# A change to a kernel

A Trainium2 kernel in raw Bass. Each change is traced through the code before it is run; then its result is given, and at the end why.

## The inputs

From the reference program:

~~~python
kernel_name = 'mk_metaformer_d1_conv_nchw256_r2_3d605d'
~~~

The reference program's inputs, by name, type and shape:

~~~text
x: float32 [16, 128, 32, 32]
L0_conv_m1_Win: float32 [2048, 1024]
L0_conv_m1_convw: float32 [1024, 1, 4]
L0_conv_m1_convb: float32 [1024]
L0_conv_m1_Wx: float32 [68, 1024]
L0_conv_m1_Wdt: float32 [1024, 64]
L0_conv_m1_bdt: float32 [1024]
L0_conv_m1_Alog: float32 [1024, 2]
L0_conv_m1_D: float32 [1024]
L0_conv_m1_Wout: float32 [1024, 1024]
L0_conv_m2_Win: float32 [2048, 1024]
L0_conv_m2_convw: float32 [1024, 1, 4]
L0_conv_m2_convb: float32 [1024]
L0_conv_m2_Wx: float32 [68, 1024]
L0_conv_m2_Wdt: float32 [1024, 64]
L0_conv_m2_bdt: float32 [1024]
L0_conv_m2_Alog: float32 [1024, 2]
L0_conv_m2_D: float32 [1024]
L0_conv_m2_Wout: float32 [1024, 1024]
L0_conv_ln1_g: float32 [1024]
L0_conv_ln1_b: float32 [1024]
L0_conv_ln2_g: float32 [1024]
L0_conv_ln2_b: float32 [1024]
L0_conv_W_mid: float32 [128, 128]
L0_conv_W_spa: float32 [1024, 1024]
L0_conv_b_spa: float32 [1024]
L0_conv_W_res: float32 [128, 128]
L0_ffn_W_gat: float32 [128, 16]
L0_ffn_att_src: float32 [4, 4]
L0_ffn_att_dst: float32 [4, 4]
L0_ffn_b_gat: float32 [16]
L0_ffn_ln_gamma: float32 [16]
L0_ffn_ln_beta: float32 [16]
L0_ffn_W1: float32 [4, 128, 256]
L0_ffn_b1: float32 [4, 256]
L0_ffn_W2: float32 [4, 256, 128]
L0_ffn_b2: float32 [4, 128]
L0_ffn_edge_index: int32 [2, 524288]
~~~

## The kernel

This version passes the check below. Parts that the changes do not touch are left out, as marked.

~~~python
from contextlib import ExitStack
import concourse.bass as bass
from concourse import mybir
ALU = mybir.AluOpType
ACT = mybir.ActivationFunctionType
AX = mybir.AxisListType
F32 = mybir.dt.float32
BF16 = mybir.dt.bfloat16
I32 = mybir.dt.int32
P = 128
LOG_P = 7
B, C, S = 16, 128, 1024
# ... lines 13 to 21 left out
NE = 524288
BINS = M // P
HEADS, EXP = 4, 4
# ... lines 25 to 33 left out
LAST_KEY = 0x60000000
KEY_LAST = 14
# ... lines 36 to 38 left out
FR = 64
LOG_FR = 6
LOG_2FR = 7
FD = 48
# ... lines 43 to 48 left out
SUMS = HEADS * (EXP + 1)
OUTS = SUMS + HEADS
class Chain:
    def __init__(self, eng, sem, base=0):
        self.eng, self.sem, self.base, self.n = eng, sem, base, 0
    def mark(self, ins):
        self.n += 1
        ins.then_inc(self.sem, 1)
        return self.n
    def wait(self, mark):
        self.eng.wait_ge(self.sem, self.base + mark)
    def __call__(self, ins, wait_apart=None):
        self.n += 1
        ins.then_inc(self.sem, 1)
        if wait_apart:
            wait_apart(self.eng, (self.sem, self.base + self.n))
        else:
            self.eng.wait_ge(self.sem, self.base + self.n)
    def end(self, per):
        assert self.n == per, (self.n, per)
def sort_plan():
    plan = []
    for k in range(1, LOG_E + 1):
        if k >= LOG_F:
            plan.append((FLIP, LOG_F - 1, k - LOG_F))
        if k > LOG_F:
            plan.append((TURN, LOG_F - 1, 0))
            plan += [(UP, LOG_F - 1, b) for b in range(k - LOG_F - 1, -1, -1)]
            plan += [(UP, LOG_F - 1 if b < LOG_F - 1 else b - 1, b) for b in range(LOG_F - 1, LOG_P - 1, -1)]
            plan.append((TURN, LOG_F - 1, 0))
        for b in range((LOG_P if k > LOG_F else k) - 1, -1, -1):
# ... lines 80 to 97 left out
PRE_TICKS = (2,) * 4 + (4, 5) * 6
EARLY_TICKS = (4,) * 15
TICKS = 3
PACKETS = 7
# ... lines 102 to 108 stand in the diff
AHEAD = 8
RES = 8
CH = QW // P
def image_end(n):
    return KC * (n // 4) + OUT_AT + (KC * (n % 4) + KC - 1) // UNITS
def sort_places(plan):
    stages, groups = {}, {}
    tick, turn, last = 0, 0, None
# ... lines 117 to 121 left out
    for n, (kind, _, _) in enumerate(plan):
        if kind == TURN:
            t, q = last
            first = PACKETS * (t + 1) + TURN_LAG[min(q, TICKS - 1)]
            for g in range(KF // QW):
                groups[divmod(first + g, PACKETS)] = (turn, g)
            turn += 1
# ... lines 129 to 140 left out
def program(nc, a, stop=99):
# ... lines 142 to 144 left out
    def sem(name):
        return ctx.enter_context(nc.semaphore(name))
# ... lines 147 to 149 left out
    with ctx:
        stage = ctx.enter_context(ExitStack())
        def sb(name, shape, dt, where=None):
            return (where or ctx).enter_context(nc.sbuf_tensor(name, shape, dt))
        def ps(name, shape, dt, where=None):
            return (where or ctx).enter_context(nc.psum_tensor(name, shape, dt))
        sorted_d, first_d, len_d, sums_d, r_d, sz_d, xt_d, v_d, tab_d = (
            scr[k] for k in ("sorted", "first", "len", "sums", "r", "sz", "xt", "v", "tab"))
        s_passed = sem("s_passed")
        def wait_apart(eng, *waits):
            for sem_, n in waits:
                eng.wait_ge(sem_, n)
            eng.sem_inc(s_passed, 1)
        ident = sb("ident", [P, P], F32)
        eps5 = sb("eps5", [P, 1], F32)
        eps6 = sb("eps6", [P, 1], F32)
        places = sb("places", [P, 4], F32)
        row_pos, b_pos, end_at = (places[:, n:n + 1] for n in range(3))
# ... lines 168 to 173 stand in the diff
        tokens = tok_t[:].rearrange("p b n -> p (b n)")
        x2_d = scr["x2"]
        s_const = sem("s_const")
        x_in = a["x"].rearrange("b c h w -> b c (h w)")
        plan = sort_plan()
        stages, groups = sort_places(plan)
        turns = [n for n, step in enumerate(plan) if step[0] == TURN]
        done_at = [0]
        for kind, _, _ in plan:
            done_at.append(done_at[-1] + {UP: 4, BOTH: 4, FLIP: 2, TURN: 0}[kind])
        def keys_in(n):
            return sum(1 for kind, _, _ in plan[:n] if kind != FLIP) % 2
        def half_done(n, half):
            kind, s, _ = plan[n - 1]
            return done_at[n - 1] + (done_at[n] - done_at[n - 1]) // 2 * (half + 1) if s == LOG_F - 1 else done_at[n]
        with ExitStack() as st, nc.Block() as block:
            w = [{k: a[f"m{m}_{k}"] for k in ("WinT", "convw", "convb", "WxT", "WdtT", "bdt", "Alog", "D", "WoutT")}
# ... lines 191 to 220 left out
            part_i = sb("part_i", [P, 1], I32, st)
            gray_i = sb("gray_i", [P, 1], I32, st)
            bit_i = sb("bit_i", [P, 8], I32, st)
# ... lines 224 to 226 left out
            row_i = sb("row_i", [P, 3], I32, st)
# ... lines 228 to 242 left out
            raw = [act[:, 2].rearrange("p k n -> p (k n)").bitcast(I32),
                   xT[:, 1].rearrange("p k n -> p (k n)").bitcast(I32)]
# ... lines 245 to 327 left out
            firsts_at = {(e, (1, 2, 4, 2)[n % 4]): n for n, e in enumerate(ends)}
            roots_at = {(e + (n % 4 == 2), (1, 2, 0, 2)[n % 4]): n for n, e in enumerate(ends)}
            seconds_at = {(e + (n % 4 > 0), (3, 0, 2, 0)[n % 4]): n for n, e in enumerate(ends)}
            mids_at = {(e + 1 + (n % 4 == 2), (3, 6, 3, 6)[n % 4]): n for n, e in enumerate(ends[:B])}
            outs_at = {e + 1 + (n % 4 == 2): n for n, e in enumerate(ends)}
            rests_at = {e - (n % 4 != 2): n for n, e in enumerate(ends) if n >= B}
# ... lines 334 to 338 left out
            pad = spare[0:1, 4 * P:5 * P].bitcast(I32)
# ... lines 340 to 353 left out
            def _(sp):
# ... lines 355 to 378 left out
                def load_ln(m):
                    for to, name in ((ln_g, "g"), (ln_b, "b")):
                        sp.dma_start(to, a[f"ln{m + 1}_{name}"].rearrange("(o n) -> o n", o=1).partition_broadcast(P)
# ... lines 382 to 389 left out
                def store_rows(b):
                    if 0 <= b < B:
                        sp.wait_ge(s_row, b + 1)
                        with nc.allow_non_contiguous_dma(reason="a row of the table to a node"):
# ... lines 394 to 442 left out
                for t in range(STEPS):
# ... lines 444 to 496 left out
                    if t == SEARCH - 1:
# ... lines 498 to 500 left out
                        sp.dma_start(sorted_d[0:NE, :].rearrange("(p c) o -> p (c o)", p=P),
                                     last_keys.bitcast(I32)).then_inc(s_stored, 16)
                        sp.wait_ge(s_const, 3)
                        for n in range(PADS):
                            sp.dma_start(sorted_d[NE + n * P:NE + (n + 1) * P, :].rearrange("(o c) x -> o (c x)", o=1),
# ... lines 506 to 520 left out
                    if t == TOK_AT - 2:
# ... lines 522 to 526 left out
                        for n, name in enumerate(("att_src", "att_dst")):
# ... lines 528 to 534 left out
            def _(g):
# ... lines 536 to 540 left out
                g.iota(part_i[:], pattern=[[0, 1]], base=0, channel_multiplier=1)
                g.wait_ge(s_const, 1)
                g.affine_select(out=ident[:], in_=ident[:], compare_op=ALU.not_equal, fill=1.0, base=0,
                                pattern=[[-1, P]], channel_multiplier=1).then_inc(s_const, 1)
# ... lines 545 to 548 left out
                for x in range(3):
                    if x == 2:
                        g.wait_ge(s_rowi, 2)
                    g.indirect_dma_start(row_of[x].bitcast(I32), None,
                                         sorted_d[0:NE, :].rearrange("(r c) o -> r (c o)", c=KF),
# ... lines 554 to 583 left out
            def _(t_):
                def turn(place):
                    if place in groups:
                        n, g = groups[place]
                        old = keys[keys_in(turns[n])]
                        t_.wait_ge(s_cmp, half_done(turns[n], g // (GB // 2)))
                        t_.wait_ge(s_tev, n * GB + g)
                        for k in range(QW // P):
                            last = t_.transpose(turn_ps[:, k * P:(k + 1) * P],
                                                old[:, g * QW + k * P:g * QW + (k + 1) * P], ident[:])
# ... lines 594 to 700 left out
                for t in range(STEPS):
# ... lines 702 to 708 left out
                    turn((t, 0))
# ... lines 710 to 713 left out
                    turn((t, 1))
# ... lines 715 to 721 left out
                    turn((t, 2))
# ... lines 723 to 729 left out
                    turn((t, 3))
                    if t < NJ:
                        in_part(t, 1, 0)
                    turn((t, 4))
                    if t < NJ:
                        in_part(t, 1, 1)
                    turn((t, 5))
# ... lines 737 to 745 left out
                    turn((t, 6))
            @block.scalar
            def _(s_):
                def turned(place):
                    if place in groups:
                        n, g = groups[place]
                        new = keys[1 - keys_in(turns[n])]
# ... lines 753 to 755 left out
                        s_.activation(new[:, g * QW:(g + 1) * QW], turn_ps[:], ACT.Copy).then_inc(s_tev, 1)
# ... lines 757 to 802 left out
                def decay(j):
                    x, m, jj = j % 2, layer(j // KC), j % KC
                    s_.wait_ge(s_dt, j + 1)
                    for i, d in enumerate((dec0, dec1)):
# ... lines 807 to 935 left out
            def _(v):
                ck = Chain(v, s_ck)
                kc, ks, kl, kb, kt = (Chain(v, x) for x in (s_pck, s_cch, s_lch, s_bch, s_tch))
# ... lines 939 to 953 left out
                def compare(old, new, s, b, half, downward):
                    lo, hi = sides(old, s, b, half)
                    to_lo, to_hi = sides(new, s, b, half)
# ... lines 957 to 1036 left out
                def norm_second(n):
# ... lines 1038 to 1041 left out
                    v.tensor_scalar(sn, out_ps[:, 2 * (n % 2):2 * (n % 2) + 2].rearrange("p h n -> p (h n)"),
                                    mv[:, n % 2, 0:1], rstd[:, 0:1], ALU.subtract, ALU.mult).then_inc(s_ls, 1)
# ... lines 1044 to 1052 left out
                def rows_before(y):
                    ck(v.tensor_scalar(row_of[y], row_of[y], bounds[:, y:y + 1], None, ALU.is_lt))
# ... lines 1055 to 1084 left out
                ck(v.tensor_scalar(gray_i[:], part_i[:], 1, None, ALU.logical_shift_left))
                ck(v.tensor_tensor(gray_i[:], gray_i[:], part_i[:], ALU.bitwise_xor))
                for n in range(8):
                    op = v.tensor_scalar(bit_i[:, n:n + 1], gray_i[:], n, 1, ALU.logical_shift_right, ALU.bitwise_and)
                ck(op)
                v.tensor_scalar(sign[:], bit_i[:], -2.0, 1.0, ALU.mult, ALU.add)
                ck(v.tensor_scalar(bin_key[:, 0:1], part_i[:], LOG_P + KEY_DST, None, ALU.logical_shift_left))
                v.tensor_scalar(gray_i[:], part_i[:], 1.0, None, ALU.add)
                ck(v.tensor_scalar(bin_key[:, 0:1], bin_key[:, 0:1], KEY_BIAS, None, ALU.bitwise_or))
                for n, x in ((1, part_i), (2, gray_i)):
                    v.tensor_scalar(bin_key[:, n:n + 1], x[:], LOG_P + KEY_LAST, LAST_KEY, ALU.logical_shift_left,
                                    ALU.bitwise_or)
                ck(v.tensor_scalar(bin_key[:, 3:4], gray_i[:], LOG_P + KEY_DST, KEY_BIAS, ALU.logical_shift_left,
                                   ALU.bitwise_or))
# ... lines 1099 to 1101 left out
                first = keys[0][:]
                high = keys[1][:].bitcast(I32)
                v.wait_ge(s_edges, 32)
                ck(v.tensor_scalar(first, src_i, 0.0, float(M), ALU.is_lt, ALU.mult))
                v.tensor_scalar(high, dst_i, LOG_M, None, ALU.logical_shift_right)
                ck(v.tensor_tensor(first, src_i, first, ALU.add))
                v.tensor_scalar(dst_i, dst_i, M - 1, None, ALU.bitwise_and)
                ck(v.tensor_scalar(high, high, 1.0, None, ALU.min))
                ck(v.scalar_tensor_tensor(out=dst_i, in0=high, scalar=float(M), in1=dst_i, op0=ALU.mult, op1=ALU.max))
                v.scalar_tensor_tensor(out=high, in0=first, scalar=float(M - 1), in1=high, op0=ALU.is_ge, op1=ALU.max)
                ck(v.tensor_scalar(src_i, first, float(M - 1), 0.0, ALU.min, ALU.max))
                ck(v.tensor_scalar(first.bitcast(I32), dst_i, KEY_DST, KEY_BIAS | KEY_EDGE, ALU.logical_shift_left,
                                   ALU.bitwise_or))
                ck(v.tensor_tensor(first.bitcast(I32), first.bitcast(I32), src_i, ALU.bitwise_or))
                ck(v.tensor_scalar(dst_i, dst_i, KEY_LAST, LAST_KEY, ALU.logical_shift_left, ALU.bitwise_or))
                v.copy_predicated(first, high, dst_i.bitcast(F32)).then_inc(s_keys, 1)
# ... lines 1118 to 1126 left out
                for t in range(STEPS):
# ... lines 1128 to 1142 left out
                    if t == SEARCH:
                        v.wait_ge(s_first, 32)
                        for y in range(3):
                            op = v.tensor_scalar(before[:, y], firsts, bounds[:, y:y + 1], None, ALU.is_lt)
# ... lines 1147 to 1150 left out
                    if t == SEARCH + 2:
                        v.wait_ge(s_rows, 32)
                        rows_before(0)
                        v.sem_inc(s_rowi, 1)
                        rows_before(1)
                    if t == SEARCH + 3:
                        v.wait_ge(s_rows, 48)
                        rows_before(2)
                        ck(v.scalar_tensor_tensor(out=ends_f[:], in0=row_f[:], scalar=float(KF), in1=n_in[:],
                                                  op0=ALU.mult, op1=ALU.add))
                        v.sem_inc(s_len, 1)
                        v.tensor_copy(row_pos[:], ends_f[:, 0:1])
                        ck(v.tensor_copy(b_pos[:], ends_f[:, 1:2]))
                        v.tensor_copy(key_at[:], row_pos[:])
                        v.tensor_copy(b_at[:], b_pos[:])
                    if t == SEARCH + 6:
                        v.wait_ge(s_lend, 48)
# ... lines 1168 to 1174 stand in the diff
                            op = v.tensor_tensor(w_att[:, n].rearrange("p h e -> p (h e)"), w_row[:, 0:H16], att[:, n, :],
                                                 ALU.mult)
                        ck(op)
                        v.tensor_reduce(w_row[:, H16:ROW].rearrange("p (n h) -> p n h", n=2), w_att, AX.X,
                                        ALU.add).then_inc(s_wt, 1)
        ys = sb("ys", [P, SLOTS, EXP, QW], F32)
        y_d = scr["y"]
        n_last = sb("n_last", [P, BINS], F32)
        dst_n = sb("dst_n", [P, BINS, HEADS], F32)
        row_last = sb("row_last", [P, ROW], F32)
# ... lines 1185 to 1190 stand in the diff
        s_fall = sem("s_fall")
        s_fell = sem("s_fell")
        s_w = sem("s_w")
        s_packed = sem("s_packed")
# ... lines 1195 to 1214 left out
        found = tokens[:, at:at + BINS * OUTS].rearrange("p (n x) -> p n x", x=OUTS)
        at += BINS * OUTS
# ... lines 1217 to 1223 left out
        base = tokens[:, at:at + BINS * HEADS].rearrange("p (n h) -> p n h", h=HEADS)
        with ExitStack() as st, nc.Block() as block:
            F1 = FR + 1
            edge_k = sb("edge_k", [P, FR], I32, st)
            work = sb("work", [P, BINS // 8 * FR], F32, st)
            same = work[:].rearrange("p (n f) -> p n f", f=FR)
            merge_k = [work[:, n * WIDE:(n + 1) * WIDE] for n in range(2)]
            kept = work[:, 2 * WIDE:4 * WIDE].rearrange("p (x f) -> p x f", x=2)
            half_k = work[:, 4 * WIDE:5 * WIDE + 1].bitcast(I32)
            drop = work[:, 5 * WIDE + 1:6 * WIDE + 2]
            n_drop = merge_k[0]
            edge_f = work[:, 6 * WIDE + 2:6 * WIDE + 2 + FR]
            node_x = sb("node_x", [P, FR + 1], I32, st)
# ... lines 1237 to 1240 left out
            n_start_i = sb("n_start_i", [P, 2, 1], I32, st)
            rem = sb("rem", [P, 1], F32, st)
            rem_row = sb("rem_row", [1, P], F32, st)
            slots_f = sb("slots_f", [1, 1], F32, st)
            slots_i = sb("slots_i", [1, 1], I32, st)
# ... lines 1246 to 1250 left out
            bin_f = sb("bin_f", [P, 1], F32, st)
            node_i = sb("node_i", [P, FR], I32, st)
            loop_k = sb("loop_k", [P, FR], I32, st)
            edge_i = sb("edge_i", [P, FR], I32, st)
            n_edge = sb("n_edge", [P, 1], F32, st)
# ... lines 1256 to 1265 stand in the diff
            by_value = sb("by_value", [P, H16 + HEADS, FR], F32, st)
            hold0 = sb("hold0", [P, HEADS, F1], F32, st)
            hold1 = sb("hold1", [P, HEADS, F1], F32, st)
            a_dst = sb("a_dst", [P, HEADS, F1], F32, st)
            sink = sb("sink", [P, HEADS, F1], F32, st)
            logit = sb("logit", [P, HEADS, F1], F32, st)
# ... lines 1272 to 1277 stand in the diff
            run = sb("run", [P, OUTS, F1], F32, st)
            dist_f = sb("dist_f", [P, FR], F32, st)
            dist = sb("dist", [P, FR], I32, st)
            hop_ps = ps("hop_ps", [P, QW], I32, st)
            hop = hop_ps[:, 0:LOG_FR * FR].rearrange("p (b f) -> p b f", f=FR)
            b_mark = hop_ps[:, LOG_FR * FR:QW]
            one_f = sb("one_f", [P, WIDE], F32, st)
            hop_k = keep_ps[:, SUMS * F1:SUMS * F1 + WIDE].bitcast(I32)
            hop_n = keep_ps[:, SUMS * F1 + WIDE:SUMS * F1 + WIDE + LOG_2FR].bitcast(I32)
            of_last_n = got[:].rearrange("p y f x -> p (y f x)")[:, 0:BINS * H16]\
                .rearrange("p (n h e) -> p n h e", h=HEADS, e=EXP)
            sums = sb("sums", [P, 2, FR, OUTS], F32, st)
# ... lines 1290 to 1293 left out
            hid = sb("hid", [P, 2, FH, QW], F32, st)
            hid_ps = ps("hid_ps", [P, FH, QW], F32, st)
            y_ps = ps("y_ps", [P, 2, QW], F32, st)
            add_r = add[:].rearrange("p h e f -> p (h e) f")
# ... lines 1298 to 1305 stand in the diff
                sp.dma_start(w2[:], a["W2"].rearrange("e (f p) d -> p e f d", p=P)).then_inc(s_mw, 16)
                with nc.allow_non_contiguous_dma(reason="small parameters, one to a partition"):
                    sp.dma_start(b1[:], a["b1"].rearrange("e (f p) -> p e f", p=P)).then_inc(s_mw, 16)
                sp.dma_start(b2[:], a["b2"].rearrange("(o e) d -> o e d", o=1)).then_inc(s_mw, 16)
# ... lines 1310 to 1328 left out
                for used in first_sems:
                    sp.sem_clear(used)
            @block.tensor
            def _(t):
# ... lines 1333 to 1358 left out
            def _(g):
                g.iota(back[:], pattern=[[-1, FR]], base=FR - 1, channel_multiplier=0,
                       allow_small_or_imprecise_dtypes=True)
                g.iota(bin_f[:], pattern=[[0, 1]], base=0, channel_multiplier=P,
                       allow_small_or_imprecise_dtypes=True)
                g.iota(lo_cap[:], pattern=[[0, 1]], base=P, channel_multiplier=P,
                       allow_small_or_imprecise_dtypes=True)
                g.iota(sum_cap[:], pattern=[[0, 1]], base=TR - FR, channel_multiplier=TR,
                       allow_small_or_imprecise_dtypes=True).then_inc(s_gc, 1)
                def load_keys():
# ... lines 1369 to 1378 stand in the diff
                        g.indirect_dma_start(got[:, y, t, :], None, tab_d[:, :],
                                             bass.IndirectOffsetOnAxis(ap=src_at[:, y, t:t + 1], axis=0))\
                            .then_inc(s_got[y], 16)
                def append(y):
                    g.indirect_dma_start(sums_d[:, :], bass.IndirectOffsetOnAxis(ap=out_at[:, y, 0:1], axis=0),
                                         sums[:, y].rearrange("p f x -> p (f x)"), None).then_inc(s_app, 16)
                load_keys()
                load_first_last()
                g.iota(b_node[:], pattern=[[1, BINS]], base=0, channel_multiplier=BINS)
                g.memset(n_last[:], 0.0)
                g.memset(hold0[:], 0.0)
                g.memset(a_dst[:], 0.0)
                g.memset(sink[:], -BIG)
                g.memset(peak[:], 0.0)
# ... lines 1393 to 1415 stand in the diff
                    pair(False)
                g.wait_ge(s_block, 1)
                append(1)
                wait_apart(g, (s_app, 32 * n + 32 * PAIRS + 16))
# ... lines 1420 to 1426 stand in the diff
                    v.memset(drop[:, 0:1], 0.0)
                    ck(v.tensor_scalar(node_i[:], back[:], next_lo[:, 0:1], lo_cap[:, 0:1], ALU.add, ALU.min))
                    v.tensor_scalar(node_x[:, 0:1], next_lo[:], float((KEY_BIAS >> KEY_DST) - 1), None, ALU.add)
                    ck(v.tensor_scalar(loop_k[:], node_i[:], KEY_DST, KEY_BIAS, ALU.logical_shift_left,
                                       ALU.bitwise_or))
                    cap = bin_key[:, 3:4].bitcast(F32)
                    for to, op in ((merge_k[0][:, 0:FR], ALU.min), (merge_k[0][:, FR:WIDE], ALU.max)):
                        last = v.scalar_tensor_tensor(out=to, in0=edge_k[:].bitcast(F32), scalar=cap,
                                                      in1=loop_k[:].bitcast(F32), op0=ALU.min, op1=op)
                    ck(last)
                    for n, b in enumerate(range(LOG_FR - 1, -1, -1)):
                        old = merge_k[n % 2][:].rearrange("p (m b r) -> p m b r", b=2, r=1 << b)
                        new = (merge_k[(n + 1) % 2][:] if b else kept[:, 0]).rearrange("p (m b r) -> p m b r", b=2, r=1 << b)
                        v.tensor_tensor(new[:, :, 0], old[:, :, 0], old[:, :, 1], ALU.min)
                        ck(v.tensor_tensor(new[:, :, 1], old[:, :, 0], old[:, :, 1], ALU.max))
                    merged = kept[:, 0].bitcast(I32)
                    odd, next_one = (merge_k[n][:].bitcast(I32) for n in range(2))
                    ck(v.tensor_scalar(half_k[:, 0:WIDE], merged, KEY_LAST, None, ALU.logical_shift_right))
                    v.tensor_scalar(odd, half_k[:, 0:WIDE], 1, None, ALU.bitwise_and)
                    ck(v.scalar_tensor_tensor(out=next_one, in0=half_k[:, 0:WIDE], scalar=1.0, in1=half_k[:, 1:WIDE + 1],
                                              op0=ALU.add, op1=ALU.is_equal))
                    ck(v.tensor_tensor(drop[:, 1:WIDE + 1], next_one, odd, ALU.is_gt))
                    ck(v.tensor_tensor_scan(n_drop[:], one_f[:], drop[:, 0:WIDE], 0.0, ALU.mult, ALU.add))
                    kept_i = kept[:].bitcast(I32)
                    ck(v.tensor_copy(kept_i[:, 1], n_drop[:]))
                    for b in range(LOG_FR):
                        d = 1 << b
                        ck(v.tensor_scalar(hop_k, kept_i[:, 1], b, 1, ALU.logical_shift_right, ALU.bitwise_and), wait_apart)
                        ck(v.copy_predicated(kept[:, :, 0:WIDE - d], hop_k[:, d:WIDE].unsqueeze(1)
                                             .to_broadcast([P, 2, WIDE - d]), kept[:, :, d:WIDE]))
                    merged = kept_i[:, 0, 0:FR]
                    v.tensor_scalar(src_at[:, y], merged, M - 1, None, ALU.bitwise_and)
                    v.tensor_scalar(node_x[:, 1:FR + 1], merged, KEY_DST, None, ALU.logical_shift_right)
                    ck(v.tensor_scalar(edge_i[:], merged, LOG_M, 1, ALU.logical_shift_right, ALU.bitwise_and))
                    if width < FR:
                        v.memset(starts[:, y, width:FR], 0.0)
                    v.tensor_tensor(starts[:, y, 0:width], node_x[:, 1:width + 1], node_x[:, 0:width], ALU.subtract)
                    ck(v.tensor_copy(edge_f[:], edge_i[:]))
                    v.tensor_scalar(dummy[:, y], edge_f[:], BIG, -BIG, ALU.mult, ALU.add)
                    v.tensor_reduce(n_start[:], starts[:, y, 0:width], AX.X, ALU.add)
                    ck(v.tensor_reduce(n_edge[:], edge_f[:, 0:width], AX.X, ALU.add))
                    v.tensor_copy(n_start_i[:, y], n_start[:])
# ... lines 1469 to 1477 stand in the diff
                    key = keys.bitcast(F32).unsqueeze(1).to_broadcast([P, part, FR])
                    for n in range(0, BINS, part):
                        mark = b_mark[:, n:n + part].bitcast(F32).unsqueeze(2).to_broadcast([P, part, FR])
# ... lines 1481 to 1486 stand in the diff
                    row = by_value[:]
                    start = starts[:, y]
                    v.tensor_scalar(hold0[:, :, 1:F1], spread(start, HEADS), -1.0, 1.0, ALU.mult, ALU.add)
                    ck(v.tensor_scalar(follows[:], start, -1.0, 1.0, ALU.mult, ALU.add))
                    v.tensor_scalar(sink[:, :, 1:F1], spread(start, HEADS), -BIG, None, ALU.mult)
                    ck(v.tensor_tensor_scan(dist_f[:], one_f[:, 0:FR], follows[:], 0.0, ALU.mult, ALU.add))
                    ck(v.tensor_tensor(dist[:], dist_f[:], start, ALU.mult))
                    for b in range(LOG_FR):
                        d = 1 << b
                        ck(v.tensor_scalar(hop[:, b], dist[:], b, 1, ALU.logical_shift_right, ALU.bitwise_and), wait_apart)
                        if b + 1 < LOG_FR:
                            ck(v.copy_predicated(dist[:, 0:FR - d], hop[:, b, d:FR], dist[:, d:FR]))
                    old = first_n[:, :, 0:FR]
                    for b in range(LOG_FR - 1, -1, -1):
                        d = 1 << b
                        new = (under, fall)[b % 2][:]
                        ck(v.tensor_copy(new, old), wait_apart)
                        ck(v.copy_predicated(new[:, :, d:FR], hop[:, b, d:FR].unsqueeze(1).to_broadcast([P, HEADS, FR - d]),
                                             old[:, :, 0:FR - d]))
                        old = new
                    for b in range(LOG_2FR):
                        last = v.tensor_scalar(hop_n[:, b:b + 1], n_start_i[:, y], b, 1, ALU.logical_shift_right,
                                               ALU.bitwise_and)
                    ck(v.tensor_tensor(hold1[:, :, 1:F1], old, spread(start, HEADS), ALU.mult))
                    ck(v.tensor_tensor(hold1[:, :, 1:F1], hold1[:, :, 1:F1], spread(dummy[:, y], HEADS), ALU.add))
                    ck(v.tensor_tensor_scan(flat(a_dst), flat(hold0), flat(hold1), 0.0, ALU.mult, ALU.add), wait_apart)
                    for b in range(LOG_2FR):
                        d = 1 << b
                        ck(v.copy_predicated(first_n[:, :, 0:WINDOW - d], hop_n[:, b:b + 1].unsqueeze(2)
                                             .to_broadcast([P, HEADS, WINDOW - d]), first_n[:, :, d:WINDOW]), wait_apart)
                    v.wait_ge(s_turned, 1)
                    v.sem_clear(s_turned)
                    ck(v.tensor_tensor(logit[:, :, 1:F1], row[:, H16:H16 + HEADS], a_dst[:, :, 1:F1], ALU.add))
                    ck(v.scalar_tensor_tensor(out=logit[:, :, 1:F1], in0=logit[:, :, 1:F1], scalar=0.2,
                                              in1=logit[:, :, 1:F1], op0=ALU.mult, op1=ALU.max))
                    ck(v.tensor_tensor_scan(flat(peak), flat(sink), flat(logit), 0.0, ALU.add, ALU.max))
                    v.tensor_tensor(under[:], logit[:, :, 1:F1], peak[:, :, 1:F1], ALU.subtract).then_inc(s_under, 1)
                    ck(v.tensor_tensor(fall[:], peak[:, :, 0:FR], peak[:, :, 1:F1], ALU.subtract))
                    v.scalar_tensor_tensor(out=fall[:], in0=fall[:], scalar=0.0, in1=sink[:, :, 1:F1], op0=ALU.min,
                                           op1=ALU.add).then_inc(s_fall, 1)
                    v.wait_ge(s_w, 1)
                    v.sem_clear(s_w)
                    ck(v.tensor_tensor(add[:, :, 0:EXP, 1:F1], row[:, 0:H16].rearrange("p (h e) f -> p h e f", e=EXP),
                                    add[:, :, EXP:EXP + 1, 1:F1].to_broadcast([P, HEADS, EXP, FR]), ALU.mult))
                    v.wait_ge(s_fell, 1)
                    v.sem_clear(s_fell)
                    v.wait_ge(s_free, 1)
                    v.sem_clear(s_free)
                    v.tensor_copy(run[:, SUMS:OUTS, 0:FR], peak[:, :, 0:FR])
                    ck(v.tensor_tensor_scan(run[:, 0:SUMS].rearrange("p x f -> p (x f)"), keep_r.rearrange("p x f -> p (x f)"),
                                            add_r.rearrange("p x f -> p (x f)"), 0.0, ALU.mult, ALU.add),
                       wait_apart)
                    for b in range(LOG_FR):
                        d = 1 << b
                        ck(v.copy_predicated(run[:, :, 0:FR - d], hop[:, b, d:FR].unsqueeze(1)
                                             .to_broadcast([P, OUTS, FR - d]), run[:, :, d:FR]), wait_apart)
                    ck(v.tensor_scalar(out_at[:, y], lo_at[:, y], bin_f[:, 0:1], sum_cap[:, 0:1], ALU.add, ALU.min))
                    v.sem_inc(s_packed, 1)
                    v.tensor_copy(logit[:, :, 0:1], peak[:, :, n:n + 1])
                    v.tensor_copy(add_r[:, :, 0:1], run[:, 0:SUMS, n:n + 1])
                    ck(v.tensor_copy(hold1[:, :, 0:1], a_dst[:, :, n:n + 1]))
                v.memset(keep_ps[:], 0.0)
                v.memset(one_f[:], 1.0)
                v.wait_ge(s_gc, 1)
# ... lines 1551 to 1569 stand in the diff
                    ck(v.tensor_scalar(slots_i[:], slots_i[:], THIRD, None, ALU.mult))
                    ck(v.tensor_scalar(rounds_i[:], slots_i[:], 16, None, ALU.logical_shift_right))
                    v.sem_inc(s_count, 1)
                def own_and_last(ck):
# ... lines 1574 to 1577 left out
                    v.tensor_scalar(base, n_last[:].unsqueeze(2).to_broadcast(nodes), 0.0, -BIG, ALU.is_equal, ALU.mult)
# ... lines 1579 to 1582 left out
                    ck(v.tensor_tensor(two[:, 1], two[:, 1], base, ALU.add))
                    ck(v.tensor_tensor(base, two[:, 0], two[:, 1], ALU.max))
                    ck(v.tensor_tensor(two, two, base.unsqueeze(1).to_broadcast([P, 2, BINS, HEADS]), ALU.subtract))
                    v.sem_inc(s_pre, 1)
# ... lines 1587 to 1589 left out
                    ck(v.tensor_tensor(two[:, 1], two[:, 1], n_last[:].unsqueeze(2).to_broadcast(nodes), ALU.mult))
                    v.tensor_tensor(more[:, :, :, EXP:EXP + 1].rearrange("p n h o -> p n (h o)"), two[:, 0], two[:, 1], ALU.add)
                    ck(v.tensor_tensor(of_last_n, of_last[:].unsqueeze(1).to_broadcast(four),
                                       two[:, 1].unsqueeze(3).to_broadcast(four), ALU.mult))
                    ck(v.tensor_tensor(more[:, :, :, 0:EXP], more[:, :, :, 0:EXP], of_last_n, ALU.add))
                def pair(r, first):
                    ck = Chain(v, s_mch)
# ... lines 1597 to 1616 stand in the diff
                    pair(2 * i, True)
                v.wait_ge(s_count, 1)
                with v.Fori(0, rounds(v)) as i:
                    pair(2 * i + 2 * PAIRS, False)
                own_and_last(Chain(v, s_mch))
            @block.scalar
            def _(s):
# ... lines 1624 to 1641 left out
                def pair(i, work=(), got_before=0):
                    for y in range(2):
                        mine = list(work[y]) if work else []
                        wait_apart(s, (s_got[y], 16 * FR * i + 16 * FR if work else 16 * FD * i + got_before))
                        s.activation(by_value[:], got[:, y, :, 0:H16 + HEADS].rearrange("p f x -> p x f"), ACT.Copy).then_inc(s_turned, 1)
                        for n in mine[0:1]:
                            expert(n)
                        s.wait_ge(s_under, 1)
                        s.sem_clear(s_under)
                        s.activation(add[:, :, EXP, 1:F1], under[:], ACT.Exp).then_inc(s_w, 1)
                        s.wait_ge(s_fall, 1)
                        s.sem_clear(s_fall)
                        s.activation(keep[:, :, :, 1:F1], fall[:].unsqueeze(2).to_broadcast([P, HEADS, EXP + 1, FR]),
                                     ACT.Exp).then_inc(s_fell, 1)
                        for n in mine[1:3]:
                            expert(n)
                        s.wait_ge(s_packed, 1)
                        s.sem_clear(s_packed)
                        wait_apart(s, (s_app, 16 * (2 * i + y) + 16))
                        s.activation(sums[:, y], run[:, :, 0:FR].rearrange("p x f -> p f x"),
                                     ACT.Copy).then_inc(s_copied, 1)
                        s.wait_ge(s_copied, 1)
                        s.sem_clear(s_copied)
                        s.sem_inc(s_block, 1)
                        s.sem_inc(s_free, 1)
                        for n in mine[3:]:
                            expert(n)
                share = [NQ_ALL * EXP * r // (2 * PAIRS) for r in range(2 * PAIRS + 1)]
                for i in range(PAIRS):
                    pair(i, [range(share[r], share[r + 1]) for r in (2 * i, 2 * i + 1)])
                outcome(NQ_ALL * EXP - 1)
                s.wait_ge(s_count, 1)
                with s.Fori(0, rounds(s)) as i:
                    pair(i + PAIRS, (), 16 * FR * PAIRS + 16 * FD - 16 * FD * PAIRS)
# ... lines 1676 to 1694 left out
        with ExitStack() as st, nc.Block() as block:
# ... lines 1696 to 1707 left out
            top = found[:, :, SUMS:OUTS]
# ... lines 1709 to 1732 left out
            def _(sp):
                for i, name in enumerate(("b_gat", "ln_gamma", "ln_beta")):
# ... lines 1735 to 1760 left out
            def _(t):
# ... lines 1762 to 1778 left out
            def _(s):
# ... lines 1780 to 1804 left out
            def _(v):
                ck = Chain(v, s_nch)
# ... lines 1807 to 1811 left out
                for i in range(EXP):
                    v.memset(rank[:, :, i:i + 1], float(EXP - 1 - i))
# ... lines 1814 to 1818 left out
                ck(v.tensor_tensor(many[:], base, top, ALU.max))
                v.tensor_tensor(below[:, 0], top, many[:], ALU.subtract)
                v.tensor_tensor(below[:, 1], base, many[:], ALU.subtract).then_inc(s_lead, 1)
# ... lines 1822 to 1834 left out
                v.tensor_tensor(agg_f, agg_f, spread(vec[0][:], H16), ALU.subtract).then_inc(s_cent, 1)
# ... lines 1836 to 1839 left out
                v.sem_inc(s_nv, 1)
# ... lines 1841 to 1848 left out
                ck(v.tensor_tensor(e_score[:], score[:], spread(vec[0][:], EXP), ALU.subtract))
                v.sem_inc(s_nv, 1)
                for d in range(1, EXP):
                    ck(v.tensor_tensor(beats[:, :, 0:EXP - d], score[:, :, 0:EXP - d], score[:, :, d:EXP], ALU.is_ge))
                    ck(v.tensor_tensor(rank[:, :, d:EXP], rank[:, :, d:EXP], beats[:, :, 0:EXP - d], ALU.add))
                    ck(v.tensor_tensor(rank[:, :, 0:EXP - d], rank[:, :, 0:EXP - d], beats[:, :, 0:EXP - d], ALU.subtract))
                v.wait_ge(s_na, 2)
                ck(v.scalar_tensor_tensor(out=gates[:], in0=rank[:], scalar=2.0, in1=e_score[:], op0=ALU.is_lt,
# ... lines 1857 to 1893 left out
SCRATCH = (("sorted", (NE + PADS * P, 1), I32), ("first", (P, 1), F32), ("len", (3, P), F32),
           ("sums", (P * TR, OUTS), F32), ("r", (B, C, S), F32), ("sz", (NJ, P, QW), F32), ("xt", (NI, P, KC, QW), F32),
# ... lines 1896 to 1928 left out
~~~

## The check

Each version is built for the chip and then run in the instruction-level simulator with its race detector on. The run must end, and the outputs must be finite and agree with the reference within bounds. A version can fail by a data race, a semaphore race, a deadlock, NaN or inf, wrong values, a read of memory that it has not written, or a refusal by the build. The simulator fills memory that was never written with NaN and refuses most reads of bytes that still belong to an earlier tile. The race detector takes semaphore waits and drains, with what follows from them, as order. Queue order serves between TensorE's matmuls and transposes, except in the row-tile case below; on another engine it does not order a compute instruction's write after an earlier compute instruction's read, whatever the distance. It also counts as data races, when nothing orders them, two engines on one PSUM bank and 32-partition quadrant, reads included; two matmuls from different row tiles of one tiling mode into one bank and quadrant; and two Pool instructions in which different Q7 cores both read or both write the same 16 partitions, the cores being counted from each operand's start partition. A wait on an engine's compute instruction covers its earlier compute instructions. Most reads of SBUF or PSUM bytes last written under another tensor's name are refused, padding included.

## Change 1, to the kernel above

~~~diff
--- before.py
+++ after.py
@@ -102,7 +102,10 @@
 TURN_LAG = (0, 2, 4)
 WIN, WOUT = 3, 4
 PAIRS = 8
-FIRST_LAST = (2 * PAIRS + 1) * FR
+FIRST_LAST = 1152
+LOG_LIST = 11
+NODE_AT = 22
+NO_NODE = 1 << 30
 PADS = -(-FIRST_LAST // P)
 NQ_ALL = B * S // QW
 SLOTS = 7
@@ -168,6 +171,7 @@
         b_over = places[0:1, 3:4]
         bin_key = sb("bin_key", [P, 4], I32)
         rounds_i = sb("rounds_i", [1, 1], I32)
+        lists_i = sb("lists_i", [1, 1], I32)
         key_at = sb("key_at", [P, 1], I32)
         b_at = sb("b_at", [P, 1], I32)
         tok_t = sb("tokens", [P, B, S], F32)
@@ -1168,7 +1172,9 @@
                         ends = len_row.rearrange("x o p -> x (o p)")
                         ck(v.tensor_tensor(len_f, ends[:, 2 * P:3 * P], ends[:, P:2 * P], ALU.subtract))
                         ck(v.tensor_reduce(b_over[:], len_f, AX.X, ALU.max))
-                        ck(v.tensor_scalar(b_over[:], b_over[:], float(-FIRST_LAST), None, ALU.add))
+                        ck(v.tensor_scalar(b_over[:], b_over[:], float(FR - 1 - FIRST_LAST), float(FR), ALU.add, ALU.max))
+                        ck(v.tensor_copy(lists_i[:], b_over[:]))
+                        ck(v.tensor_scalar(lists_i[:], lists_i[:], LOG_FR, None, ALU.logical_shift_right))
                         v.sem_inc(s_rnd, 1)
                         v.wait_ge(s_tw, 48)
                         for n in range(2):
@@ -1185,6 +1191,8 @@
         s_gc = sem("s_gc")
         s_key = sem("s_key")
         s_last = sem("s_last")
+        s_more = sem("s_more")
+        s_list = sem("s_list")
         s_idx = sem("s_idx")
         s_got = [sem("s_got0"), sem("s_got1")]
         s_mch = sem("s_mch")
@@ -1256,10 +1264,12 @@
             next_lo = sb("next_lo", [P, 1], F32, st)
             lo_at = sb("lo_at", [P, 2, 1], F32, st)
             out_at = sb("out_at", [P, 2, 1], I32, st)
-            b_first = sb("b_first", [P, FIRST_LAST], I32, st)
-            b_k = sb("b_k", [P, 2, FR], I32, st)
+            b_first = sb("b_first", [P, FIRST_LAST + 1], I32, st)
+            b_k = sb("b_k", [P, FR], I32, st)
+            place_f = sb("place_f", [P, BINS], F32, st)
+            list_at = sb("list_at", [P, 1], F32, st)
+            n_nodes = sb("n_nodes", [P, 1], F32, st)
             b_node = sb("b_node", [P, BINS], I32, st)
-            n_same = sb("n_same", [P, BINS], F32, st)
             src_at = sb("src_at", [P, 2, FR], I32, st)
             follows = sb("follows", [P, FR], F32, st)
             got = sb("got", [P, 2, FR, ROW], F32, st)
@@ -1272,6 +1282,7 @@
             peak = sb("peak", [P, HEADS, F1], F32, st)
             fall = sb("fall", [P, HEADS, FR], F32, st)
             under = sb("under", [P, HEADS, FR], F32, st)
+            n_same = under[:].rearrange("p h f -> p (h f)")[:, 0:BINS]
             keep_ps = ps("keep_ps", [P, 3 * QW], F32, st)
             keep = keep_ps[:, 0:SUMS * F1].rearrange("p (h e f) -> p h e f", h=HEADS, e=EXP + 1)
             add = sb("add", [P, HEADS, EXP + 1, F1], F32, st)
@@ -1298,8 +1309,13 @@
             keep_r = keep.rearrange("p h e f -> p (h e) f")
             def flat(x):
                 return x[:].rearrange("p h f -> p (h f)")
+            list_w = run[:].rearrange("p x f -> p (x f)")[:, 0:FIRST_LAST].bitcast(I32)
+            list_f = sums[:, 0].rearrange("p f x -> p (f x)")[:, 0:FIRST_LAST + 1]
+            list_i = list_f.bitcast(I32)
             def rounds(eng):
                 return eng.value_load(rounds_i[0:1, 0:1], min_val=1, max_val=(NE + P + 2 * FD) // (2 * FD))
+            def lists(eng):
+                return eng.value_load(lists_i[0:1, 0:1], min_val=1, max_val=NE // FR)
             @block.sync
             def _(sp):
                 sp.dma_start(w1[:], a["W1"].rearrange("e d f -> d e f")).then_inc(s_mw, 16)
@@ -1369,10 +1385,10 @@
                     g.indirect_dma_start(edge_k[:], None, sorted_d[:, :],
                                          bass.IndirectOffsetOnAxis(ap=key_at[:, 0:1], axis=0)).then_inc(s_key, 16)
                 def load_first_last():
-                    g.indirect_dma_start(b_first[:], None, sorted_d[:, :],
+                    g.indirect_dma_start(b_first[:, 0:FIRST_LAST], None, sorted_d[:, :],
                                          bass.IndirectOffsetOnAxis(ap=b_at[:, 0:1], axis=0)).then_inc(s_last, 16)
-                def load_last(y):
-                    g.indirect_dma_start(b_k[:, y], None, sorted_d[:, :],
+                def load_last():
+                    g.indirect_dma_start(b_k[:], None, sorted_d[:, :],
                                          bass.IndirectOffsetOnAxis(ap=b_at[:, 0:1], axis=0)).then_inc(s_last, 16)
                 def gather(y, n):
                     for t in range(n):
@@ -1393,23 +1409,31 @@
                 g.memset(logit[:], 0.0)
                 g.memset(add[:], 0.0)
                 g.memset(hold1[:], 0.0)
-                g.memset(run[:], 0.0)
+                g.memset(run[:].rearrange("p x f -> p (x f)")[:, FIRST_LAST:OUTS * F1], 0.0)
+                g.iota(list_w, pattern=[[1 << LOG_LIST, FIRST_LAST]], base=1 << LOG_LIST, channel_multiplier=0)
+                g.iota(place_f[:], pattern=[[1, BINS]], base=0, channel_multiplier=0,
+                       allow_small_or_imprecise_dtypes=True)
                 g.memset(sums[:, 1], 0.0).then_inc(s_block, 1)
                 g.memset(sums[:, 0], 0.0).then_inc(s_gc, 1)
                 g.sem_inc(s_free, 1)
-                def pair(first):
+                def more_lists():
+                    with g.Fori(0, lists(g)):
+                        g.wait_ge(s_more, 1)
+                        g.sem_clear(s_more)
+                        load_last()
+                def pair(first, begin=False):
                     for y in range(2):
                         g.wait_ge(s_idx, 1)
                         g.sem_clear(s_idx)
                         load_keys()
-                        if not first:
-                            load_last(1 - y)
                         gather(y, FR if first else FD)
+                        if begin and not y:
+                            more_lists()
                         g.wait_ge(s_block, 1)
                         g.sem_clear(s_block)
                         append(1 - y)
-                for _ in range(PAIRS):
-                    pair(True)
+                for i in range(PAIRS):
+                    pair(True, i == 0)
                 g.wait_ge(s_count, 1)
                 n = rounds(g)
                 with g.Fori(0, n):
@@ -1420,7 +1444,7 @@
                 g.sem_inc(s_appended, 1)
             @block.vector
             def _(v):
-                def merge(ck, r, y, last_on, width):
+                def merge(ck, r, y, width):
                     v.wait_ge(s_key, 16 * r + 16)
                     v.tensor_copy(lo_at[:, y], next_lo[:])
                     v.memset(half_k[:, WIDE:WIDE + 1], 0)
@@ -1469,9 +1493,6 @@
                     v.tensor_tensor(next_lo[:], next_lo[:], n_start[:], ALU.add)
                     ck(v.tensor_tensor(row_pos[:], row_pos[:], n_edge[:], ALU.add))
                     ck(v.tensor_copy(key_at[:], row_pos[:]))
-                    if last_on:
-                        ck(v.tensor_scalar(b_pos[:], b_pos[:], float(last_on), float(NE), ALU.add, ALU.min))
-                        ck(v.tensor_copy(b_at[:], b_pos[:]))
                     v.sem_inc(s_idx, 1)
                 def count(ck, keys):
                     part = BINS // 8
@@ -1481,6 +1502,63 @@
                         ck(v.tensor_tensor(same[:], key, mark, ALU.is_equal))
                         ck(v.tensor_reduce(n_same[:, n:n + part], same[:], AX.X, ALU.add))
                     ck(v.tensor_tensor(n_last[:], n_last[:], n_same[:], ALU.add))
+                def count_first(ck):
+                    n_all = FIRST_LAST
+                    node, bit, node_f, far_f, here, gone = (work[:, n * BINS:(n + 1) * BINS] for n in range(6))
+                    word = [work[:, n * BINS:(n + 1) * BINS].bitcast(I32) for n in (6, 7)]
+                    bit, far = bit.bitcast(I32), node.bitcast(I32)
+                    gone = gone.bitcast(I32)
+                    v.tensor_scalar(list_at[:], bin_f[:], float(LAST_KEY >> KEY_LAST), None, ALU.add)
+                    v.memset(gone, NO_NODE)
+                    ck(v.tensor_scalar(b_first[:, 0:n_all], b_first[:, 0:n_all], KEY_LAST, None, ALU.logical_shift_right))
+                    v.memset(b_first[:, n_all:n_all + 1], BINS)
+                    v.memset(list_f[:, 0:1], 0.0)
+                    ck(v.tensor_scalar(b_first[:, 0:n_all], b_first[:, 0:n_all], list_at[:, 0:1], float(BINS), ALU.subtract,
+                                       ALU.min))
+                    ck(v.tensor_tensor(list_f[:, 1:n_all + 1], b_first[:, 1:n_all + 1], b_first[:, 0:n_all], ALU.is_equal))
+                    v.tensor_scalar(b_first[:, 0:n_all], b_first[:, 0:n_all], NODE_AT, None, ALU.logical_shift_left)
+                    ck(v.tensor_tensor_scan(list_f[:, 0:n_all], list_f[:, 0:n_all], list_f[:, 0:n_all], 0.0, ALU.add, ALU.max))
+                    v.tensor_tensor(n_nodes[:], list_f[:, n_all - 1:n_all], list_f[:, n_all:n_all + 1], ALU.add)
+                    ck(v.tensor_tensor(list_w, list_w, list_f[:, 0:n_all], ALU.add))
+                    v.tensor_scalar(n_nodes[:], n_nodes[:], -1.0, float(n_all), ALU.mult, ALU.add)
+                    ck(v.tensor_tensor(list_w, list_w, b_first[:, 0:n_all], ALU.bitwise_or))
+                    for b in range(LOG_LIST):
+                        d = 1 << b
+                        if d < n_all:
+                            ck(v.tensor_scalar(list_i[:, 0:n_all], list_w, b, 1, ALU.logical_shift_right, ALU.bitwise_and))
+                            ck(v.copy_predicated(list_w[:, 0:n_all - d], list_i[:, d:n_all], list_w[:, d:n_all]), wait_apart)
+                    v.tensor_scalar(here, place_f[:], n_nodes[:, 0:1], None, ALU.is_lt)
+                    ck(v.tensor_scalar(far, list_w[:, 0:BINS], NODE_AT, None, ALU.logical_shift_right))
+                    ck(v.tensor_tensor(far_f, far, place_f[:], ALU.subtract))
+                    ck(v.tensor_tensor(far, far_f, here, ALU.mult))
+                    v.tensor_scalar(bit, here, -1.0, 1.0, ALU.mult, ALU.add)
+                    ck(v.tensor_scalar(word[0], list_w[:, 0:BINS], NO_NODE - (1 << LOG_LIST), None, ALU.bitwise_and))
+                    ck(v.tensor_tensor(word[0], word[0], far, ALU.bitwise_or))
+                    ck(v.copy_predicated(word[0], bit, gone), wait_apart)
+                    for n, b in enumerate(range(LOG_P - 1, -1, -1)):
+                        d = 1 << b
+                        old, new = word[n % 2], word[(n + 1) % 2]
+                        v.tensor_copy(new, old)
+                        ck(v.tensor_scalar(bit, old, b, 1, ALU.logical_shift_right, ALU.bitwise_and))
+                        ck(v.copy_predicated(new, bit, gone), wait_apart)
+                        ck(v.copy_predicated(new[:, d:BINS], bit[:, 0:BINS - d], old[:, 0:BINS - d]), wait_apart)
+                    last = word[LOG_P % 2]
+                    v.tensor_scalar(far, last, NODE_AT, None, ALU.logical_shift_right)
+                    ck(v.tensor_scalar(bit, last, LOG_LIST, (1 << LOG_LIST) - 1, ALU.logical_shift_right, ALU.bitwise_and))
+                    ck(v.tensor_tensor(here, far, place_f[:], ALU.is_equal))
+                    ck(v.tensor_tensor(node_f, here, bit, ALU.mult))
+                    ck(v.tensor_tensor_scan(far_f, node_f, node_f, 0.0, ALU.max, ALU.max))
+                    v.tensor_copy(n_last[:, 0:1], far_f[:, 0:1])
+                    ck(v.tensor_tensor(n_last[:, 1:BINS], far_f[:, 1:BINS], far_f[:, 0:BINS - 1], ALU.subtract))
+                def count_more():
+                    with v.Fori(0, lists(v)) as i:
+                        ck = Chain(v, s_list)
+                        ck(v.tensor_scalar(b_pos[:], b_pos[:], float(FR), float(NE), ALU.add, ALU.min))
+                        ck(v.tensor_copy(b_at[:], b_pos[:]))
+                        v.sem_inc(s_more, 1)
+                        v.wait_ge(s_last, 16 * i + 32)
+                        count(ck, b_k[:])
+                        v.sem_clear(s_list)
                 def spread(x, n):
                     return x.unsqueeze(1).to_broadcast([P, n, FR])
                 def compute(ck, y, n):
@@ -1551,19 +1629,17 @@
                 ck = Chain(v, s_mch)
                 v.tensor_copy(out_at[:, 1], sum_cap[:])
                 ck(v.tensor_copy(next_lo[:], bin_f[:]))
-                merge(ck, 0, 0, 0, FR)
+                merge(ck, 0, 0, FR)
                 v.wait_ge(s_mw, 96)
                 v.memset(first_n[:, :, P:WINDOW], 0.0)
                 ck(v.tensor_copy(first_n[:, :, 0:P].rearrange("p h n -> p n h"), dst_n[:]))
-                v.wait_ge(s_last, 16)
                 v.wait_ge(s_gc, 2)
                 ck(v.tensor_scalar(b_mark, b_node[:], KEY_LAST, LAST_KEY, ALU.logical_shift_left, ALU.bitwise_or))
-                count(ck, b_first[:, 0:FR])
+                ck(v.tensor_scalar(b_pos[:], b_pos[:], float(FIRST_LAST - FR), None, ALU.add))
                 v.sem_clear(s_mch)
                 def loop_rounds(ck):
                     v.wait_ge(s_remd, 32)
                     ck(v.tensor_reduce(slots_f[:], rem_row[:], AX.X, ALU.max))
-                    ck(v.tensor_tensor(slots_f[:], slots_f[:], b_over[:], ALU.max))
                     ck(v.tensor_scalar(slots_f[:], slots_f[:], float(2 * FD), float(2 * FD), ALU.add, ALU.max))
                     ck(v.tensor_copy(slots_i[:], slots_f[:]))
                     ck(v.tensor_scalar(slots_i[:], slots_i[:], LOG_GROUP, None, ALU.logical_shift_right))
@@ -1597,20 +1673,21 @@
                     for y in range(2):
                         if first:
                             turn = r + y + 1 == 2 * PAIRS
-                            merge(ck, r + y + 1, 1 - y, FIRST_LAST if turn else 0, FD if turn else FR)
+                            merge(ck, r + y + 1, 1 - y, FD if turn else FR)
                             if r + y + 2 == 2 * PAIRS:
                                 ck(v.scalar_tensor_tensor(out=rem[:], in0=next_lo[:], scalar=-1.0, in1=lo_cap[:],
                                                           op0=ALU.mult, op1=ALU.add))
                                 ck(v.tensor_tensor(rem[:], rem[:], end_at[:], ALU.add))
                                 ck(v.tensor_tensor(rem[:], rem[:], row_pos[:], ALU.subtract))
                                 v.sem_inc(s_rem, 1)
-                            count(ck, b_first[:, (r + y + 1) * FR:(r + y + 2) * FR])
+                            if r + y == 0:
+                                v.wait_ge(s_last, 16)
+                                count_first(ck)
+                                count_more()
                             if turn:
                                 loop_rounds(ck)
                         else:
-                            v.wait_ge(s_last, 16 * (r + y + 1) - 16 * (2 * PAIRS - 1))
-                            merge(ck, r + y + 1, 1 - y, FR, FD)
-                            count(ck, b_k[:, 1 - y])
+                            merge(ck, r + y + 1, 1 - y, FD)
                         compute(ck, y, FR if first else FD)
                     v.sem_clear(s_mch)
                 for i in range(PAIRS):
~~~

### Trace

1. Hunks in order.
- Constants: FIRST_LAST goes from 1088 to 1152, PADS stays 9. LOG_LIST, NODE_AT and NO_NODE are new.
- `lists_i` [1,1] is new and is computed from `b_over` before `s_rnd`.
- New semaphores `s_more`, `s_list`.
- `b_first` is 1153 wide and `b_k` is single. `place_f`, `list_at`, `n_nodes` are new. `n_same` becomes a view of `under`.
- `list_w` is a view of `run`; `list_f` and `list_i` are views of `sums[:, 0]`.
- Pool: narrowed `run` memset, two iotas, `more_lists` loop; `load_last` leaves `pair`.
- Vector: `merge` loses the `b_pos` step; `count_first` and `count_more` run once at r+y==0; the `s_last` waits move.

2. Shapes. OUTS = 24, F1 = 65, so `run` has 1560 words and `list_w` takes 0..1151. `sums[:, 0]` has 1536 words, above 1153. `under` has 256 words. With BINS = 128 (implied by `LOG_P` in the expansion and `first_n[:, :, 0:P]`), `work` has 16·64 = 1024 words, and the eight slices of 128 fill it exactly. The load reads at most NE+1152 = NE+PADS·P. All in bounds.

3. `lists_i`. max(len−1089, 64) >> 6 is at least 1, matching `min_val=1`. For len = 1217 it gives 128 >> 6 = 2, covering 1152+128 keys. `b_pos` gets +1088, then +64 per trip, so the first extra list starts at +1152 with no gap. The +1088 write comes after the block-one writes; `b_at` is rewritten only after `s_last ≥ 16`, which closes the first DMA's read of it.

4. Handshake `s_more`/`s_last`. Trip 0: Vector increments `s_more`, Pool waits, clears, issues the load, `s_last` reaches 32, and Vector waits 16·0+32. Trip 1: the increment follows the `s_last` wait, which follows the clear, and `count`'s chained reads of `b_k` precede it. Pool enters `more_lists` after `gather(0, FR)`. Vector's merge for r=1 needs `s_key ≥ 32`, issued before that. Does merge 1's `s_idx` increment race the clear? It follows `s_key ≥ 32`, which follows Pool's clear, so it is ordered. No cycle results: Vector reaches `count_more` without needing anything Pool issues later.

5. `s_list`. Chain restarts at base 0 on each trip, and the last instruction of `count` is waited on before `sem_clear(s_list)`. The clear follows its waits.

6. Initial writers. The `list_w` and `place_f` iotas precede `memset(sums[:, 0]).then_inc(s_gc, 1)`, and Vector waits `s_gc ≥ 2`, which covers earlier Pool instructions. The memset of `run` and the iota touch disjoint columns. The two are consecutive Pool instructions starting at partition 0, so each core writes its own 16 partitions. `b_first` column 1152 is written by `v.memset(..., BINS)` before the chained subtract and read one step later. `n_same` in `under` is fully written by eight reduces before the add, and `compute` later overwrites `under` after chained waits.

7. `sums[:, 0]` as scratch. Pool's first `append(1 - y)` at y=0 reads `sums[:, 1]`. Scalar writes `sums[:, 0]` after `s_packed`, which follows `count_first`. `append(0)` waits `s_block` from Scalar. The scratch use is ordered.

8. `run` after scratch use. The scan rewrites rows 0..19 (words 0..1299), covering the 1152 scratch words. Rows 20..23 stay zeroed by the memset from 1152 up. No stale integer bits survive into `sums`.

9. Neighbours inside `count_first`, looking for a write after an unwaited read. The Trainium skill, "VectorE: DVE Perf Modes", warns that same-engine read-after-write needs a semaphore.
- `list_at` and `gone` are unchained and covered by the next ck. `work` was last read in merge, and all those reads are covered by later ck.
- `is_equal` is chained, then the shift of `b_first` is unchained, and the scan's ck covers it before the `bitwise_or`.
- `n_nodes` add is unchained, then a ck on `list_w`, then the `n_nodes` rewrite, which the next ck covers. `list_i` is written after that ck, so the reads of `list_f` are closed.
- Compaction: each step is chained both ways.
- `here` is unchained and covered by the ck on `far`. `far` is rewritten after the chained read in `far_f`.
- `bit` is unchained and covered. Expansion: `tensor_copy(new, old)` follows the chained predicated copy that read the earlier `old`.
- End: `far` unchained then ck; `n_last[:, 0:1]` unchained then ck. Pool's `memset(n_last)` is covered by `s_gc ≥ 2`.

10. In-place `copy_predicated(list_w[0:n−d], ..., list_w[d:n])`. The source lies above the destination, so an ascending pass reads before it overwrites. It has several inputs, so the two-port split for single-source ops does not engage. The scan has out equal to both inputs with exact overlap, so each element is read before it is written.

11. Values. A scan with op add then max, on e: state = max(e+state, e), a running sum of e. With `list_f[0] = 0`, entry i holds the count of j ≤ i where key j equals key j−1. `list_f[n_all]` is outside the scan and holds the last flag. So n_nodes = 1152 − total equals, the number of run ends. The sentinel run of BINS joins the pad at 1152, so it has no end. Which element should hop? For a run end at i, the distance is the number of non-ends before i, that is the equalities among j ≤ i, so the count is right. Keys 3,3,5 give distances 0,1,1, and slot 0 takes element 1 at b=0, slot 1 takes element 2. For 3,3,3,5 the distances are 0,1,2,2: b=0 gives slot 0 ← e1; b=1 gives slot 0 ← e2, slot 1 ← e3. This is correct, and has the same structure as the monotone hop in merge.

12. Precision. (i+1)·2048 + dist ≤ 1152·2048+1151 < 2^22 is exact in fp32 and clear of bit 22. node ≤ 128 << 22 = 2^29 < NO_NODE. The key >> 14 is about 98304 + bin·128, exact. The mask 2^30−2^11 = 2^11·(2^19−1) is representable.

13. Expansion. far = node − place is ≥ 0 and monotone, moved high bit first, and vacated slots become `gone`, whose low bits are 0 and whose node 256 matches no place. The max scan of end positions, differenced, gives counts per node. Extra lists add through `count`, and keys of later bins match no mark, assuming `b_node` marks as before.

14. Legality. Shift and bitwise ops keep int32 in and out. Arithmetic and bitwise ops are not mixed within one instruction. Masks are int32 in SBUF at partition 0. The `list_w` iota is int32; `place_f` carries the allow flag. SBUF growth is about 0.3 KiB. A second `Fori` with `value_load` on Pool and Vector needs registers whose budget the Trainium skill does not say.

15. Weighing. No fault certain on every schedule was found. The riskiest new access is `list_f` inside `sums[:, 0]` and `list_w` inside `run`, closed by `v.wait_ge(s_gc, 2)` before and by `s_packed` and the full scan after. A residual risk is a build refusal or a semaphore race in the new loop. The forecast is a pass.

Verdict before the run: it passes the check (chance of passing: 62 in 100).

### Result

The version passed the check. It also gave the right result on a Trainium2 chip.

## Why change 1 passed

A near version failed with a data race:

~~~text
RaceCondition: Single-core race (core 0)
WRITE(run) without proper synchronization with prior op WRITE(run) which is Pool instruction #92, but this WRITE is only synchronized with Pool instructions through #76.
Prior Instruction I-15253 :  PL Memset out=[dt.float32@run_set:[[1560, 128], [1, 1560]]] mode=Const constant=0 
Current Instruction I-15254 :  PL Iota out=[dt.int32@run_set:[[1560, 128], [1, 1152]]] pattern=[[2048, 1152]] base=2048 channel_multiplier=0 
~~~

From that version to this one:

~~~diff
--- before.py
+++ after.py
@@ -1410,5 +1410,5 @@
                 g.memset(add[:], 0.0)
                 g.memset(hold1[:], 0.0)
-                g.memset(run[:], 0.0)
+                g.memset(run[:].rearrange("p x f -> p (x f)")[:, FIRST_LAST:OUTS * F1], 0.0)
                 g.iota(list_w, pattern=[[1 << LOG_LIST, FIRST_LAST]], base=1 << LOG_LIST, channel_multiplier=0)
                 g.iota(place_f[:], pattern=[[1, BINS]], base=0, channel_multiplier=0,
~~~

The change borrows live buffers as scratch: `list_w` is the first 1152 words of `run`, and `list_f` is 1153 words of `sums[:, 0]`. The easiest break is the Pool set-up of `run`. The near version kept `g.memset(run[:], 0.0)` before `g.iota(list_w, ...)`, so I-15253 wrote all 1560 words and I-15254 rewrote the first 1152. The message states the deciding rule: the second write overlaps Pool instruction #92 but is synchronized only through #76, so the race detector does not take Pool queue order as ordering two overlapping writes. Here the memset covers `[:, FIRST_LAST:OUTS * F1]`, words 1152..1559, disjoint from the iota's 0..1151, so no order is needed. Before the change the full memset was safe because no other printed Pool instruction wrote `run`.

Vector reaches `list_w` only after `v.wait_ge(s_gc, 2)`, met by `g.memset(sums[:, 0], 0.0).then_inc(s_gc, 1)`, which under the check's rule covers the earlier iota. The scan into `run` in `compute` rewrites words 0..1299 of `run`, so no list word reaches `sums`. Scalar overwrites `sums[:, 0]` only after `s_packed`. Both Pool writes start at partition 0, and the Trainium skill, "GPSIMD Engine Reference", warns of a Pool instruction reading partitions that a different Q7 core wrote, which these two writes do not do; no chip run of the near version is shown.

The trace in hindsight. Step 6 decided it by noting that the memset and the iota touch disjoint columns; steps 7 and 8 closed the scratch use. Step 8 is false at "Rows 20..23 stay zeroed": `v.tensor_copy(run[:, SUMS:OUTS, 0:FR], peak[:, :, 0:FR])` writes columns 0..63 of those rows in every `compute`, and only column 64 keeps the zero. Step 14 is false at "SBUF growth is about 0.3 KiB": per partition `b_first` gains 260 bytes, `b_k` loses 256, `place_f` adds the 512 that `n_same` gives up, and `list_at`, `n_nodes` and `lists_i` add 12, so the declared shapes grow by 16 bytes. BINS = 128 in step 2 rested on left-out lines; the assumption of step 13 holds, since the `b_node` iota and the `b_mark` line are printed and unchanged. The result settles the register doubt of step 14 and the residual risks of step 15 for the inputs run; more than one trip of `more_lists` is not shown by any printed run.

To carry over. When a change adds a Pool initialiser, from the same start partition, over part of a buffer that an earlier Pool memset clears, check that the two ranges are disjoint or that a semaphore wait or an explicit drain stands between them, since the check does not take Pool queue order as ordering overlapping writes.
